# A change to a kernel

A Trainium2 kernel in raw Bass. Each change is traced through the code before it is run; then its result is given, and at the end why.

## The inputs

From the reference program:

~~~python
kernel_name = 'mk_hybrid_d2_jaxref_r8_ac4a48'
~~~

The reference program's inputs, by name, type and shape:

~~~text
L0_attn_a_x: float32 [1, 2048, 128]
L0_attn_a_Wk: float32 [128, 128]
L0_attn_a_Wq: float32 [128, 128]
L0_attn_a_Wv: float32 [128, 128]
L0_attn_a_Wu: float32 [128, 128]
L0_attn_a_bu: float32 [128]
L0_attn_b_norm_g: float32 [128]
L0_attn_b_norm_b: float32 [128]
L0_attn_b_in_proj_w: float32 [512, 128]
L0_attn_b_conv_w: float32 [256, 4]
L0_attn_b_conv_b: float32 [256]
L0_attn_b_x_proj_w: float32 [40, 256]
L0_attn_b_dt_proj_w: float32 [256, 8]
L0_attn_b_dt_proj_b: float32 [256]
L0_attn_b_log_A: float32 [256, 16]
L0_attn_b_Dp: float32 [256]
L0_attn_b_out_proj_w: float32 [128, 256]
L0_ffn_w12: float32 [8, 512, 128]
L0_ffn_w3: float32 [8, 128, 256]
L0_ffn_gate_w: float32 [8, 128]
L1_attn_a_Wq: float32 [128, 128]
L1_attn_a_Wk: float32 [128, 128]
L1_attn_a_Wv: float32 [128, 128]
L1_attn_a_Wo: float32 [128, 128]
L1_attn_a_bo: float32 [128]
L1_attn_b_W_in: float32 [384, 128]
L1_attn_b_W_out: float32 [128, 128]
L1_attn_b_W_g1: float32 [128, 128]
L1_attn_b_W_g2: float32 [128, 128]
L1_attn_b_ln_w: float32 [128]
L1_ffn_gate_w: float32 [16, 128]
L1_ffn_e_bias: float32 [16]
L1_ffn_gate_proj: float32 [16, 64, 128]
L1_ffn_up_proj: float32 [16, 64, 128]
L1_ffn_down_proj: float32 [16, 128, 64]
L1_ffn_shared_gate_w: float32 [64, 128]
L1_ffn_shared_up_w: float32 [64, 128]
L1_ffn_shared_down_w: float32 [128, 64]
~~~

## The kernel

This version passes the check below. Parts that the changes do not touch are left out, as marked.

~~~python
from contextlib import ExitStack
import numpy as np
import concourse.bass as bass
from concourse import mybir
ALU = mybir.AluOpType
ACT = mybir.ActivationFunctionType
F32 = mybir.dt.float32
BF16 = mybir.dt.bfloat16
F32R = mybir.dt.float32r
U32 = mybir.dt.uint32
AX_X = mybir.AxisListType.X
P = 128
T = 2048
NT = T // P
CH = 512
NC_ = T // CH
TPC = CH // P
EPS = 1e-5
# ... lines 19 to 21 left out
DI, DS, DCONV, DTR = 256, 16, 4, 8
ND = DI // P
E1, I1, GROUPS, TOPG, TOP1 = 16, 64, 4, 2, 4
SCALING = 2.5
LEVELS = 7
class Line:
    def __init__(self, sem):
        self.sem, self.n = sem, 0
    def mark(self, ins):
        self.n += 1
        ins.then_inc(self.sem, 1)
    def wait(self, eng):
        eng.wait_ge(self.sem, self.n)
    def after(self, eng, ins):
        self.mark(ins)
        self.wait(eng)
class Core:
    def __init__(self, nc, ctx):
        self.nc, self.ctx = nc, ctx
        self.w = {}
        self.stage_sems = []
        self.dve_line = Line(self.sem("dve_line"))
        self.act_line = Line(self.sem("act_line"))
    def sem(self, name):
        self.stage_sems.append(self.nc.alloc_semaphore(name=name))
        return self.stage_sems[-1]
    def sb(self, name, shape, dt=F32):
        return self.ctx.enter_context(self.nc.sbuf_tensor(name, shape, dt))
# ... lines 50 to 53 left out
def tile_of(a, t):
    return a[:, t * P:(t + 1) * P]
class LayerNorm:
    def __init__(self, core, ctx, name, src, out, outT, gain=None, shift=None, banks=(0, 1), high=None):
        nc = core.nc
        self.core, self.src, self.out, self.outT = core, src, out, outT
        self.high = high
        self.gain, self.shift, self.banks = gain, shift, banks
        def sb(n, shape):
            return ctx.enter_context(nc.sbuf_tensor(f"{name}_{n}", shape, F32))
        self.stats = sb("stats", [P, NT, 6])
        self.mv = sb("mv", [P, NT, 2])
        self.veps = sb("veps", [P, NT])
        self.root = sb("root", [P, NT])
        self.warm = sb("warm", [P, 1])
# ... lines 69 to 71 left out
        self.rstd = sb("rstd", [P, NT])
        self.var_ready = core.sem(f"{name}_var_ready")
        self.rooted = core.sem(f"{name}_rooted")
        self.normed = core.sem(f"{name}_normed")
        self.turned = core.sem(f"{name}_turned")
        self.T_ready = core.sem(f"{name}_T_ready")
    def vector(self, dve, after_norm=lambda i: None, after_stats=lambda i: None):
        nc, line = self.core.nc, self.core.dve_line
        for i, part in enumerate(self.parts):
# ... lines 81 to 100 left out
    def scalar(self, act, after_root=lambda i: None):
        nc = self.core.nc
        self.core.act_line.after(act, nc.scalar.activation(self.warm[:], self.core.one[:], ACT.Sqrt))
        for i, part in enumerate(self.parts):
            act.wait_ge(self.var_ready, i + 1)
            nc.scalar.activation(self.root[:, part], self.veps[:, part], ACT.Sqrt).then_inc(self.rooted, 1)
            after_root(i)
            if self.outT is not None:
                self.copy_turned(act, range(part.start // TPC, part.stop // TPC))
    def copy_turned(self, act, chunks):
        nc = self.core.nc
        for c in chunks:
            act.wait_ge(self.turned, c + 1)
            bank = self.core.ps[:, self.banks[c % 2], :]
# ... lines 115 to 123 left out
    def tensor(self, pe, then=lambda c: None):
        nc, core = self.core.nc, self.core
        for c in range(NC_):
            if c >= 2:
                pe.wait_ge(self.T_ready, c - 1)
            for k in range(TPC):
                pe.wait_ge(self.normed, c * TPC + k + 1)
                last = nc.tensor.transpose(core.ps[:, self.banks[c % 2], k * P:(k + 1) * P],
                                           self.out[:, c * TPC + k, :], core.ident[:])
            last.then_inc(self.turned, 1)
            for done in {0: (0,), 1: (), NC_ - 1: (NC_ - 2, NC_ - 1)}.get(c, (c - 1,)):
                then(done)
class SplitRows:
    def __init__(self, core, ctx, tag, units, width):
        nc = core.nc
        self.core = core
        self.x_high = ctx.enter_context(nc.sbuf_tensor(f"{tag}_x_high", [P, T], F32R))
        self.x_low = ctx.enter_context(nc.sbuf_tensor(f"{tag}_x_low", [P, T], F32R))
        self.w_high = ctx.enter_context(nc.sbuf_tensor(f"{tag}_w_high", [P, units, width], F32R))
        self.w_low = ctx.enter_context(nc.sbuf_tensor(f"{tag}_w_low", [P, units, width], F32R))
        self.x_cut = core.sem(f"{tag}_x_cut")
        self.w_rounded = core.sem(f"{tag}_w_rounded")
        self.w_cut = core.sem(f"{tag}_w_cut")
    def round_weight(self, u, weight):
        self.core.nc.scalar.copy(self.w_high[:, u, :], weight).then_inc(self.w_rounded, 1)
    def cut_weight(self, dve, u, weight):
        dve.wait_ge(self.w_rounded, u + 1)
        self.core.nc.vector.tensor_tensor(self.w_low[:, u, :], weight, self.w_high[:, u, :].bitcast(F32),
                                          ALU.subtract).then_inc(self.w_cut, 1)
    def cut_rows(self, dve, c, ln):
        dve.wait_ge(ln.T_ready, c + 1)
        cols = slice(c * CH, (c + 1) * CH)
        self.core.nc.vector.tensor_tensor(self.x_low[:, cols], self.core.xnT[:, cols],
                                          self.x_high[:, cols].bitcast(F32), ALU.subtract).then_inc(self.x_cut, 1)
    def matmul(self, bank, u, cols, chunk):
        nc = self.core.nc
# ... lines 160 to 165 stand in the diff
    NPART, KROWS = 3, 6 * HD
    HALF = P // 2
    ROWS = HALF + KROWS + NPART
    QPARTS = ((0, 3), (0, 2), (0, 1))
    KTIMES = (3, 2, 1)
    RING = 4
# ... lines 172 to 176 left out
    S_BANK, S_RING, O_BANK = 4, 3, 7
    VROWS = 2 * HD
    with ExitStack() as ctx:
        def sb(name, shape, dt=F32):
            return ctx.enter_context(nc.sbuf_tensor(name, shape, dt))
        xn, xnT = core.xn, core.xnT
        ln = LayerNorm(core, ctx, "ln_a", core.x, xn, xnT)
# ... lines 184 to 188 left out
        probs = sb("probs", [P, RING, T])
# ... lines 190 to 238 left out
        block = ctx.enter_context(nc.Block())
# ... lines 240 to 465 left out
            def body(j, units, first=False):
                for us in range(units):
                    if us % NT == 2 and not (first and us == 2):
                        evacuate(j * NBUF + (us // NT - 1))
                    unit(j, us, first and us < RING)
# ... lines 471 to 476 left out
        def _(dve):
# ... lines 478 to 481 left out
            for which in range(2):
                base = 3 * NC_ * which
                for step in range(3):
                    for c in range(NC_):
                        cols = slice(c * CH, (c + 1) * CH)
                        rest, (p0, p1, p2) = whole[which][:, cols], (parts[:, which, p, cols] for p in range(NPART))
                        if step == 0:
                            dve.wait_ge(first_parts, which * NC_ + c + 1)
                            ins = nc.vector.tensor_tensor(rest, rest, p0, ALU.subtract)
# ... lines 491 to 532 left out
    nc, line = core.nc, core.dve_line
    ne = scores.shape[-1]
    kth = top8[:, :, k - 1:k].to_broadcast([P, NT, ne])
    line.mark(nc.vector.tensor_tensor(work["gt"][:], scores, kth, ALU.is_gt))
    line.after(dve, nc.vector.tensor_tensor(work["eq"][:], scores, kth, ALU.is_equal))
    line.mark(nc.vector.tensor_tensor_scan(out=work["nth"][:].rearrange("p t e -> p (t e)"),
                                           data0=keep[:].rearrange("p t e -> p (t e)"),
                                           data1=work["eq"][:].rearrange("p t e -> p (t e)"),
                                           initial=0.0, op0=ALU.mult, op1=ALU.add))
    line.after(dve, nc.vector.tensor_reduce(work["above"][:], work["gt"][:], AX_X, ALU.add))
    line.after(dve, nc.vector.tensor_scalar(work["room"][:], work["above"][:], -1.0, float(k), ALU.mult, ALU.add))
    line.after(dve, nc.vector.tensor_tensor(work["nth"][:], work["nth"][:],
                                            work["room"][:].unsqueeze(2).to_broadcast([P, NT, ne]), ALU.is_le))
    line.after(dve, nc.vector.tensor_tensor(work["nth"][:], work["nth"][:], work["eq"][:], ALU.mult))
    line.after(dve, nc.vector.tensor_tensor(work["sel"][:], work["gt"][:], work["nth"][:], ALU.add))
# ... lines 548 to 550 left out
    UNITS = E0 * NH
    UP, DOWN = 0, 4
    with ExitStack() as ctx:
        def sb(name, shape, dt=F32):
            return ctx.enter_context(nc.sbuf_tensor(f"{tag}_{name}", shape, dt))
        cut = SplitRows(core, ctx, tag, E0, 2 * H0)
        ln = LayerNorm(core, ctx, f"ln_{tag}", core.x, core.xn, core.xnT, banks=(4, 5), high=cut.x_high)
        xnT = core.xnT
        AHEAD = 4
        scores = sb("scores", [P, NT, E0])
        top8 = sb("top8", [P, NT, 8])
        keep = sb("keep", [P, NT, E0])
        work = {n: sb(n, [P, NT, E0]) for n in ("gt", "eq", "nth", "sel")}
        work.update({n: sb(n, [P, NT]) for n in ("above", "room")})
        expd = sb("expd", [P, NT, E0])
        probs = sb("probs", [P, NT, E0])
        total = sb("total", [P, NT])
        gate = [sb(f"gate{i}", [P, CH]) for i in range(2)]
        hidden = [sb(f"hidden{i}", [P, NH, CH]) for i in range(2)]
        scored = core.sem(f"{tag}_scored")
        exp_in = core.sem(f"{tag}_exp_in")
        exp_out = core.sem(f"{tag}_exp_out")
        up_done = core.sem(f"{tag}_up")
        gate_done = core.sem(f"{tag}_gate")
        hidden_done = core.sem(f"{tag}_hidden")
        down_done = core.sem(f"{tag}_down")
        added = core.sem(f"{tag}_added")
        block = ctx.enter_context(nc.Block())
# ... lines 579 to 581 left out
            def up(j, u, chunk):
                e, half = u // NH, u % NH
                if isinstance(j, int) and half == 0:
                    pe.wait_ge(cut.w_cut, e + 1)
                if not (isinstance(j, int) and u < 2):
                    pe.wait_ge(hidden_done, j * UNITS + (u - 1))
                for k in range(2):
                    col = (k * NH + half) * P
                    cut.matmul(core.ps[:, UP + 2 * (u % 2) + k, :], e, slice(col, col + P), chunk).then_inc(up_done, 1)
# ... lines 591 to 600 left out
            def body(j, chunk):
                for e in range(E0):
                    for half in range(NH):
                        if e or not isinstance(j, int):
                            up(j, e * NH + half, chunk)
                    if e:
                        down(j, e - 1)
                down(j, E0 - 1)
# ... lines 609 to 626 left out
            def silu(j, units):
                for u in units:
                    act.wait_ge(up_done, j * (2 * UNITS) + (2 * u + 1))
                    if not (isinstance(j, int) and u < 2):
                        act.wait_ge(hidden_done, j * UNITS + (u - 1))
                    nc.scalar.activation(gate[u % 2][:], core.ps[:, UP + 2 * (u % 2), :], ACT.Silu).then_inc(gate_done, 1)
# ... lines 633 to 647 left out
            def multiply(j, u):
                dve.wait_ge(gate_done, j * UNITS + (u + 1))
                dve.wait_ge(up_done, j * (2 * UNITS) + (2 * u + 2))
                e = u // NH
                if not (isinstance(j, int) and e < 2) and u % NH == 0:
                    dve.wait_ge(down_done, j * E0 + (e - 1))
                nc.vector.tensor_tensor(hidden[e % 2][:, u % NH, :], gate[u % 2][:], core.ps[:, UP + 2 * (u % 2) + 1, :],
                                        ALU.mult).then_inc(hidden_done, 1)
# ... lines 656 to 660 left out
            def cut_rows(i):
                if i:
                    cut.cut_rows(dve, 0, ln)
# ... lines 664 to 677 left out
            line.after(dve, nc.vector.tensor_tensor(expd[:], expd[:], work["sel"][:], ALU.mult))
# ... lines 679 to 711 left out
        def sb(name, shape, dt=F32):
            return ctx.enter_context(nc.sbuf_tensor(f"s_{name}", shape, dt))
        delta = [sb(f"delta{d}", [P, T]) for d in range(ND)]
        xn2 = delta[0][:].rearrange("p (t d) -> p t d", d=P)
        xnT = core.xnT
# ... lines 717 to 721 left out
        xs = [sb(f"xs{d}", [P, T]) for d in range(ND)]
# ... lines 723 to 774 left out
        UNITS = DS * ND
        block = ctx.enter_context(nc.Block())
# ... lines 777 to 785 left out
            def body(j, cols):
                for s in range(DS):
                    if not (isinstance(j, int) and s < B_RING):
                        sp.wait_ge(dbx_done, j * UNITS + (s - B_RING + 1) * ND)
                    sp.dma_start(b_rows[s % B_RING][:],
                                 b_dram[s:s + 1, cols].to_broadcast([P, CH])).then_inc(b_loaded[s % B_RING], 16)
# ... lines 792 to 1062 left out
def linear_attention(core):
    nc, w = core.nc, core.w
    SCALE = float(HD) ** -0.5 / P
    with ExitStack() as ctx:
        def sb(name, shape, dt=F32):
            return ctx.enter_context(nc.sbuf_tensor(f"l_{name}", shape, dt))
        ln = LayerNorm(core, ctx, "ln_l", core.x, core.xn, core.xnT)
        xnT = core.xnT
# ... lines 1071 to 1088 left out
        turned = core.sem("l_turned")
# ... lines 1090 to 1096 left out
        added = core.sem("l_added")
        bias_added = core.sem("l_bias")
        block = ctx.enter_context(nc.Block())
        @block.gpsimd
        def _(pool):
            core.loaded(pool, "bo")
            pool.wait_ge(ln.normed, NT)
            for t in range(NT):
                nc.gpsimd.tensor_tensor(core.x[:, t, :], core.x[:, t, :], w["bo"][:], ALU.add).then_inc(bias_added, 1)
# ... lines 1106 to 1155 left out
        def _(act):
# ... lines 1157 to 1175 left out
        def _(dve):
# ... lines 1177 to 1181 left out
            for g in range(NC_):
                dve.wait_ge(qv_done, 2 * g + 1)
                src = core.ps[:, 6, :].rearrange("p (k d) -> p k d", d=P)
                cols = slice(g * TPC, (g + 1) * TPC)
                line.after(dve, nc.vector.tensor_reduce(q_max[:, cols], src, AX_X, ALU.max))
                nc.vector.tensor_tensor(q_tok[:, cols, :], src, q_max[:, cols].unsqueeze(2).to_broadcast([P, TPC, P]),
                                        ALU.subtract).then_inc(q_shifted, 1)
            for g in range(NC_):
                dve.wait_ge(q_exp, g + 1)
                cols = slice(g * TPC, (g + 1) * TPC)
                line.mark(nc.vector.tensor_reduce(q_sum[:, cols], q_tok[:, cols, :], AX_X, ALU.add))
            line.wait(dve)
            line.after(dve, nc.vector.reciprocal(q_sum[:], q_sum[:]))
            dve.wait_ge(k_exp, 1)
            line.after(dve, nc.vector.reciprocal(k_max[:], k_sum[:]))
# ... lines 1197 to 1202 left out
            for t in range(NT):
                if t % TPC == 0:
                    dve.wait_ge(out_done, t // TPC + 1)
                nc.vector.scalar_tensor_tensor(out=core.x[:, t, :],
                                               in0=core.ps[:, 4 + t // TPC, (t % TPC) * P:(t % TPC + 1) * P],
                                               scalar=q_sum[:, t:t + 1], in1=core.x[:, t, :],
                                               op0=ALU.mult, op1=ALU.add).then_inc(added, 1)
            dve.wait_ge(added, NT)
def experts_top4(core, tag):
    nc, w = core.nc, core.w
# ... lines 1213 to 1397 stand in the diff
        def sb(name, shape, dt=F32):
            return ctx.enter_context(nc.sbuf_tensor(f"g_{name}", shape, dt))
        ln = LayerNorm(core, ctx, "ln_g", core.x, core.xn, core.xnT)
        xnT = core.xnT
        qT = sb("qT", [P, T])
        fT = sb("fT", [P, T])
# ... lines 1404 to 1409 left out
        gate = sb("gate", [P, NT, P])
# ... lines 1411 to 1414 left out
        o_gated, o_normed, o_T = core.xn, k_tok, kd[0]
        ln_o = LayerNorm(core, ctx, "ln_go", o_gated, o_normed, o_T[:], w["ln_w"][:], None)
# ... lines 1417 to 1425 left out
        turned = core.sem("g_turned")
# ... lines 1427 to 1432 left out
        added = core.sem("g_added")
        block = ctx.enter_context(nc.Block())
# ... lines 1435 to 1441 left out
        def _(pool):
# ... lines 1443 to 1453 left out
        def _(pe):
# ... lines 1455 to 1457 left out
            for name in ("lg", "q", "g1", "v", "gate"):
                for c in range(NC_):
# ... lines 1460 to 1465 left out
                    bank = core.ps[:, 4 + n % 4, :]
# ... lines 1467 to 1556 left out
        def _(dve):
# ... lines 1558 to 1566 left out
            def take(step):
                for g in range(NC_):
# ... lines 1569 to 1571 left out
                    if step == 0:
                        ins = nc.vector.tensor_tensor(dst, src, core.ident[:].unsqueeze(1).to_broadcast([P, TPC, P]),
# ... lines 1574 to 1606 left out
            for t in range(1, NT):
# ... lines 1608 to 1612 left out
                else:
                    dve.wait_ge(state_done, t - 1)
                    ins = nc.vector.scalar_tensor_tensor(out=states[:, t, :], in0=states[:, t - 1, :],
# ... lines 1616 to 1670 left out
def constants():
# ... lines 1672 to 1677 left out
    earlier = np.tril(np.ones((GROUPS, GROUPS), np.float32), -1)
    return {"pick": pick, "masks": np.stack(masks, 1).astype(np.int32),
            "earlier": np.broadcast_to(earlier.reshape(1, -1), (P, GROUPS * GROUPS))}
def stack(nc, x, out, weights, ident, stages):
    with ExitStack() as ctx:
        core = Core(nc, ctx)
        core.ps = ctx.enter_context(nc.psum_tensor("ps", [P, 8, CH], F32))
        core.x = core.sb("x_res", [P, NT, P])
        core.xn = core.sb("xn", [P, NT, P])
        core.xnT = core.sb("xnT", [P, T])
        core.ident = core.sb("ident", [P, P])
        core.one = core.sb("one", [P, 1])
        core.o_zeroed = core.sem("o_zeroed")
        x_loaded, out_stored = core.sem("x_loaded"), core.sem("out_stored")
        w_loaded = {}
        for name, ap in weights.items():
            core.w[name] = core.sb(f"w_{name}", list(ap.shape), ap.dtype)
            w_loaded[name] = core.sem(f"loaded_{name}")
        def loaded(eng, *names):
            for n in names:
                eng.wait_ge(w_loaded[n], 16)
# ... lines 1699 to 1701 left out
        core.loaded = loaded
        core.load_weights = load_weights
        with nc.Block() as block:
            @block.vector
            def _(dve):
                core.dve_line.after(dve, nc.vector.memset(core.one[:], 1.0))
            @block.sync
            def _(sp):
                sp.dma_start(core.ident[:], ident).then_inc(x_loaded, 16)
                sp.dma_start(core.x[:], x[0].rearrange("(t p) d -> p t d", p=P)).then_inc(x_loaded, 16)
# ... lines 1712 to 1718 stand in the diff
            @block.sync
            def _(sp):
                sp.dma_start(out[0].rearrange("(t p) d -> p t d", p=P), core.x[:]).then_inc(out_stored, 16)
                sp.wait_ge(out_stored, 16)
                for name in weights:
                    sp.wait_ge(w_loaded[name], 16)
STAGES = ((softmax_attention,), (experts_top2, "e1"), (selective_scan,), (experts_top2, "e2"),
          (linear_attention,), (experts_top4, "m1"), (gated_linear_attention,), (experts_top4, "m2"))
def kernel(**inputs):
# ... lines 1728 to 1731 left out
    def given(name, a):
        a = np.ascontiguousarray(a)
        arrays[name] = a
        return nc.dram_tensor(name, a.shape, mybir.dt.from_np(a.dtype), kind="ExternalInput").ap()
    x = given("x_dram", inputs["L0_attn_a_x"])
    ident = given("ident_dram", np.eye(P, dtype=np.float32))
    for name, (source, layout) in WEIGHTS.items():
        sources = (source,) if isinstance(source, str) else source
# ... lines 1740 to 1742 left out
    out = nc.dram_tensor("out_dram", (1, T, P), F32, kind="ExternalOutput").ap()
# ... lines 1744 to 1746 left out
~~~

## The check

Each version is built for the chip and then run in the instruction-level simulator with its race detector on. The run must end, and the outputs must be finite and agree with the reference within bounds. A version can fail by a data race, a semaphore race, a deadlock, NaN or inf, wrong values, a read of memory that it has not written, or a refusal by the build. The simulator fills memory that was never written with NaN and refuses most reads of bytes that still belong to an earlier tile.

## Change 1, to the kernel above

~~~diff
--- before.py
+++ after.py
@@ -160,6 +160,67 @@
         nc.tensor.matmul(bank, self.w_high[:, u, cols], self.x_high[:, chunk], start=True, stop=False)
         nc.tensor.matmul(bank, self.w_low[:, u, cols], self.x_high[:, chunk], start=False, stop=False)
         return nc.tensor.matmul(bank, self.w_high[:, u, cols], self.x_low[:, chunk], start=False, stop=True)
+class ChunkNorm:
+    def __init__(self, core, ctx, name, src, out, outT, bank, high, low):
+        nc = core.nc
+        self.core, self.src, self.out, self.outT = core, src, out, outT
+        self.bank, self.high, self.low = bank, high, low
+        def sb(n, shape):
+            return ctx.enter_context(nc.sbuf_tensor(f"{name}_{n}", shape, F32))
+        self.stats = sb("stats", [P, NT, 6])
+        self.mv = sb("mv", [P, NT, 2])
+        self.veps = sb("veps", [P, NT])
+        self.power = sb("power", [P, TPC])
+        self.rstd = sb("rstd", [P, NT])
+        self.power_set = core.sem(f"{name}_power_set")
+        self.var_ready = core.sem(f"{name}_var_ready")
+        self.rooted = core.sem(f"{name}_rooted")
+        self.normed = core.sem(f"{name}_normed")
+        self.turned = core.sem(f"{name}_turned")
+        self.T_ready = core.sem(f"{name}_T_ready")
+        self.x_cut = core.sem(f"{name}_x_cut")
+    def stat_rows(self, dve, c):
+        nc, line = self.core.nc, self.core.dve_line
+        tiles = range(c * TPC, (c + 1) * TPC)
+        for t in tiles:
+            line.mark(nc.vector.bn_stats(self.stats[:, t, :], self.src[:, t, :]))
+        line.wait(dve)
+        for t in tiles:
+            line.mark(nc.vector.bn_aggr(self.mv[:, t, :], self.stats[:, t, :]))
+        line.wait(dve)
+        part = slice(c * TPC, (c + 1) * TPC)
+        nc.vector.tensor_scalar(self.veps[:, part], self.mv[:, part, 1], EPS, None, ALU.add).then_inc(self.var_ready, 1)
+    def set_power(self, pool):
+        self.core.nc.gpsimd.memset(self.power[:], -0.5).then_inc(self.power_set, 1)
+        pool.wait_ge(self.power_set, 1)
+    def root(self, pool, c):
+        part = slice(c * TPC, (c + 1) * TPC)
+        pool.wait_ge(self.var_ready, c + 1)
+        self.core.nc.gpsimd.tensor_tensor(self.rstd[:, part], self.veps[:, part], self.power[:],
+                                          ALU.pow).then_inc(self.rooted, 1)
+    def norm_rows(self, dve, c):
+        dve.wait_ge(self.rooted, c + 1)
+        for t in range(c * TPC, (c + 1) * TPC):
+            self.core.nc.vector.tensor_scalar(self.out[:, t, :], self.src[:, t, :], self.mv[:, t, 0:1],
+                                              self.rstd[:, t:t + 1], ALU.subtract, ALU.mult).then_inc(self.normed, 1)
+    def turn(self, pe, c):
+        nc, core = self.core.nc, self.core
+        for k in range(TPC):
+            pe.wait_ge(self.normed, c * TPC + k + 1)
+            last = nc.tensor.transpose(core.ps[:, self.bank, k * P:(k + 1) * P], self.out[:, c * TPC + k, :],
+                                       core.ident[:])
+        last.then_inc(self.turned, 1)
+    def copy_turned(self, act, c):
+        nc = self.core.nc
+        act.wait_ge(self.turned, c + 1)
+        bank, cols = self.core.ps[:, self.bank, :], slice(c * CH, (c + 1) * CH)
+        nc.scalar.copy(self.high[:, cols], bank)
+        nc.scalar.copy(self.outT[:, cols], bank).then_inc(self.T_ready, 1)
+    def cut_rows(self, dve, c):
+        cols = slice(c * CH, (c + 1) * CH)
+        dve.wait_ge(self.T_ready, c + 1)
+        self.core.nc.vector.tensor_tensor(self.low[:, cols], self.core.ps[:, self.bank, :],
+                                          self.high[:, cols].bitcast(F32), ALU.subtract).then_inc(self.x_cut, 1)
 def softmax_attention(core):
     nc, w = core.nc, core.w
     SCALE = float(HD) ** -0.5
@@ -1213,185 +1274,322 @@
     PAIRS = E1 // 2
     UNITS = PAIRS + 1
     PG = E1 // GROUPS
-    UP, DOWN, S_BANK = 0, 4, 7
+    SETS, P_RING = 3, 6
+    DOWN, SCRATCH = 2 * SETS, 2 * SETS + 1
+    LAST = NC_ * UNITS
     with ExitStack() as ctx:
         def sb(name, shape, dt=F32):
             return ctx.enter_context(nc.sbuf_tensor(f"{tag}_{name}", shape, dt))
-        ln = LayerNorm(core, ctx, f"ln_{tag}", core.x, core.xn, core.xnT, banks=(4, 5))
+        cut = SplitRows(core, ctx, tag, UNITS, 2 * P)
         xnT = core.xnT
+        ln = ChunkNorm(core, ctx, f"ln_{tag}", core.x, core.xn, xnT, SCRATCH, cut.x_high, cut.x_low)
         scores = sb("scores", [P, NT, E1])
         choice = sb("choice", [P, NT, E1])
         tmp_scores = sb("tmp_scores", [P, NT, E1])
         top8 = sb("top8", [P, NT, 8])
-        keep = sb("keep", [P, NT, E1])
-        work = {n: sb(n, [P, NT, E1]) for n in ("gt", "eq", "nth", "sel")}
-        work.update({n: sb(n, [P, NT]) for n in ("above", "room")})
-        hi = sb("hi", [P, NT * GROUPS, 2])
-        lo = sb("lo", [P, NT * GROUPS, 2])
-        g_best = sb("g_best", [P, NT * GROUPS])
-        g_next = sb("g_next", [P, NT * GROUPS])
-        g_low = sb("g_low", [P, NT * GROUPS])
-        g_beats = sb("g_beats", [P, NT * GROUPS, GROUPS])
-        g_ties = sb("g_ties", [P, NT * GROUPS, GROUPS])
-        g_rank = sb("g_rank", [P, NT * GROUPS])
-        probs = sb("probs", [P, NT, E1 + 1])
-        total = sb("total", [P, NT])
-        gate = [sb(f"gate{i}", [P, CH]) for i in range(2)]
-        hidden = [sb(f"hidden{i}", [P, CH]) for i in range(2)]
+        keep = sb("keep", [P, TPC, E1])
+        gt, eq, nth, sel = (sb(n, [P, TPC, E1]) for n in ("gt", "eq", "nth", "sel"))
+        above, room, total = (sb(n, [P, TPC]) for n in ("above", "room", "total"))
+        hi, lo = (sb(n, [P, TPC * GROUPS, 2]) for n in ("hi", "lo"))
+        g_best, g_next, g_low, g_rank = (sb(n, [P, TPC * GROUPS]) for n in ("g_best", "g_next", "g_low", "g_rank"))
+        g_beats, g_ties = (sb(n, [P, TPC, GROUPS, GROUPS]) for n in ("g_beats", "g_ties"))
+        probs = sb("probs", [P, NT, E1])
+        probsT = sb("probsT", [E1, CH])
+        spread = [sb(f"spread{i}", [P, CH]) for i in range(P_RING)]
+        gate = [sb(f"gate{i}", [P, CH]) for i in range(SETS)]
+        hidden = [sb(f"hidden{i}", [P, CH]) for i in range(SETS)]
+        warm = sb("warm", [P, 1])
+        pd = nc.dram_tensor(f"{tag}_probs_dram", (NC_, E1, CH), F32).ap()
         scored = core.sem(f"{tag}_scored")
         tanh_done = core.sem(f"{tag}_tanh")
+        probs_ready = core.sem(f"{tag}_probs_ready")
+        probs_turned = core.sem(f"{tag}_probs_turned")
+        probs_copied = core.sem(f"{tag}_probs_copied")
+        probs_stored = core.sem(f"{tag}_probs_stored")
+        spread_loaded = [core.sem(f"{tag}_spread_loaded{i}") for i in range(P_RING)]
         up_done = core.sem(f"{tag}_up")
         gate_done = core.sem(f"{tag}_gate")
+        scaled = core.sem(f"{tag}_scaled")
         hidden_done = core.sem(f"{tag}_hidden")
         down_done = core.sem(f"{tag}_down")
         added = core.sem(f"{tag}_added")
         block = ctx.enter_context(nc.Block())
-        def experts(u):
-            return 2 if u < PAIRS else 1
-        ADDS = (2 * PAIRS + 1) * TPC
+        def rows_of(u):
+            return P if u else I1
+        @block.sync
+        def _(sp):
+            for c in range(NC_):
+                sp.wait_ge(probs_copied, c + 1)
+                sp.dma_start(pd[c], probsT[:]).then_inc(probs_stored, 16)
+                sp.wait_ge(probs_stored, 16 * (c + 1))
+                for pair in range(PAIRS):
+                    m = c * PAIRS + pair
+                    if m >= P_RING:
+                        sp.wait_ge(scaled, m - P_RING + 1)
+                    for i in range(2):
+                        sp.dma_start(spread[m % P_RING][i * I1:(i + 1) * I1, :],
+                                     pd[c, 2 * pair + i:2 * pair + i + 1, :].to_broadcast([I1, CH])).then_inc(
+                                         spread_loaded[m % P_RING], 16)
+        @block.gpsimd
+        def _(pool):
+            ln.set_power(pool)
+            ln.root(pool, 0)
+            ln.root(pool, 1)
+            for g in range(LAST):
+                c, u = g // UNITS, g % UNITS
+                if u:
+                    m = c * PAIRS + u - 1
+                    pool.wait_ge(gate_done, g + 1)
+                    pool.wait_ge(spread_loaded[m % P_RING], 32 * (m // P_RING + 1))
+                    nc.gpsimd.tensor_tensor(gate[g % SETS][:], gate[g % SETS][:], spread[m % P_RING][:],
+                                            ALU.mult).then_inc(scaled, 1)
+                if u == 7 and c + 2 < NC_:
+                    ln.root(pool, c + 2)
         @block.tensor
         def _(pe):
-            core.loaded(pe, "gate1", "w_up1", "w_down1", "sh_up", "sh_down")
-            def up(j, u, chunk):
-                if not (isinstance(j, int) and u < 2):
-                    pe.wait_ge(hidden_done, j * UNITS + (u - 1))
+            def score(c):
+                pe.wait_ge(ln.T_ready, c + 1)
+                if c:
+                    pe.wait_ge(ln.x_cut, c + 1)
+                bank = SCRATCH if c else DOWN
+                for k in range(TPC):
+                    last = nc.tensor.matmul(core.ps[:, bank, k * E1:(k + 1) * E1], tile_of(xnT, c * TPC + k),
+                                            w["gate1"][:], start=True, stop=True)
+                last.then_inc(scored, 1)
+            def turn_probs(c):
+                pe.wait_ge(probs_ready, c + 1)
+                if c == 0:
+                    pe.wait_ge(ln.x_cut, 1)
+                for k in range(TPC):
+                    last = nc.tensor.transpose(core.ps[0:E1, SCRATCH, k * P:(k + 1) * P], probs[:, c * TPC + k, :],
+                                               core.ident[:])
+                last.then_inc(probs_turned, 1)
+            def up(g):
+                c, u = g // UNITS, g % UNITS
+                cols = slice(c * CH, (c + 1) * CH)
+                if g >= SETS:
+                    pe.wait_ge(hidden_done, g - SETS + 1)
+                if u == 0:
+                    pe.wait_ge(ln.x_cut, c + 1)
+                if c == 0:
+                    pe.wait_ge(cut.w_cut, 1 + (u + 1) // 2)
                 for k in range(2):
-                    weight = w["w_up1"][:, u, k, :] if u < PAIRS else w["sh_up"][:, k, :]
-                    nc.tensor.matmul(core.ps[:, UP + 2 * (u % 2) + k, :], weight, chunk,
-                                     start=True, stop=True).then_inc(up_done, 1)
-            def down(j, u):
-                pe.wait_ge(hidden_done, j * UNITS + (u + 1))
-                if isinstance(j, int) and u == 1:
+                    cut.matmul(core.ps[:, 2 * (g % SETS) + k, :], u, slice(k * P, (k + 1) * P), cols).then_inc(up_done, 1)
+            def down(g):
+                c, u = g // UNITS, g % UNITS
+                pe.wait_ge(hidden_done, g + 1)
+                if u == 0 and c == 0:
                     pe.wait_ge(tanh_done, 1)
-                elif not isinstance(j, int) or u > 1:
-                    pe.wait_ge(added, j * ADDS + max(u - 1, 0) * 2 * TPC)
+                elif u == 0:
+                    pe.wait_ge(added, c)
                 for k in range(TPC):
-                    for i in range(experts(u)):
-                        part = slice(I1 * i, I1 * (i + 1))
-                        weight = w["w_down1"][part, u, :] if u < PAIRS else w["sh_down"][:]
-                        last = nc.tensor.matmul(core.ps[:, DOWN + 2 * (u % 2) + i, k * P:(k + 1) * P],
-                                                hidden[u % 2][part, k * P:(k + 1) * P], weight, start=True, stop=True)
+                    weight = w["w_down1"][:, u - 1, :] if u else w["sh_down"][:]
+                    last = nc.tensor.matmul(core.ps[:, DOWN, k * P:(k + 1) * P],
+                                            hidden[g % SETS][0:rows_of(u), k * P:(k + 1) * P], weight,
+                                            start=u == 0 and k == 0,
+                                            stop=u == UNITS - 1 and k == TPC - 1)
                 last.then_inc(down_done, 1)
-            def body(j, chunk):
-                for u in range(UNITS):
-                    if u >= 2 or not isinstance(j, int):
-                        up(j, u, chunk)
-                    if u:
-                        down(j, u - 1)
-                down(j, UNITS - 1)
-            def start(c):
-                pe.wait_ge(ln.T_ready, c + 1)
-                for t in range(c * TPC, (c + 1) * TPC):
-                    last = nc.tensor.matmul(core.ps[:, S_BANK, t * E1:(t + 1) * E1], tile_of(xnT, t), w["gate1"][:],
-                                            start=True, stop=True)
-                if c == 0:
-                    for u in range(2):
-                        up(0, u, xnT[:, 0:CH])
-                if c == NC_ - 1:
-                    last.then_inc(scored, 1)
-            ln.tensor(pe, start)
-            body(0, xnT[:, 0:CH])
-            with pe.Fori(1, NC_) as j:
-                body(j, xnT[:, bass.ds(j * CH, CH)])
+            core.loaded(pe, "gate1", "w_down1", "sh_down")
+            ln.turn(pe, 0)
+            score(0)
+            up(0)
+            turn_probs(0)
+            for g in range(1, SETS):
+                up(g)
+            for g in range(LAST):
+                c, u = g // UNITS, g % UNITS
+                if g == 1:
+                    pe.wait_ge(probs_copied, 1)
+                    ln.turn(pe, 1)
+                    score(1)
+                if u == 7 and c + 1 < NC_:
+                    turn_probs(c + 1)
+                if u == 8 and c + 2 < NC_:
+                    pe.wait_ge(probs_copied, c + 2)
+                    ln.turn(pe, c + 2)
+                if u == 0 and c and c + 1 < NC_:
+                    score(c + 1)
+                down(g)
+                if g + SETS < LAST:
+                    up(g + SETS)
         @block.scalar
         def _(act):
-            def silu(j, units):
-                for u in units:
-                    act.wait_ge(up_done, j * (2 * UNITS) + (2 * u + 1))
-                    if not (isinstance(j, int) and u < 2):
-                        act.wait_ge(hidden_done, j * UNITS + (u - 1))
-                    nc.scalar.activation(gate[u % 2][:], core.ps[:, UP + 2 * (u % 2), :],
-                                         ACT.Silu).then_inc(gate_done, 1)
-            ln.scalar(act)
-            act.wait_ge(scored, 1)
-            nc.scalar.activation(scores[:], core.ps[:, S_BANK, 0:NT * E1].rearrange("p (t e) -> p t e", e=E1),
-                                 ACT.Tanh, scale=0.5).then_inc(tanh_done, 1)
-            silu(0, range(UNITS))
-            with act.Fori(1, NC_) as j:
-                silu(j, range(UNITS))
+            def tanh(c):
+                act.wait_ge(scored, c + 1)
+                bank = SCRATCH if c else DOWN
+                nc.scalar.activation(scores[:, c * TPC:(c + 1) * TPC, :],
+                                     core.ps[:, bank, 0:TPC * E1].rearrange("p (t e) -> p t e", e=E1),
+                                     ACT.Tanh, scale=0.5).then_inc(tanh_done, 1)
+            def silu(g):
+                u = g % UNITS
+                act.wait_ge(up_done, 2 * g + 1)
+                if g >= SETS:
+                    act.wait_ge(hidden_done, g - SETS + 1)
+                nc.scalar.activation(gate[g % SETS][0:rows_of(u), :], core.ps[0:rows_of(u), 2 * (g % SETS), :],
+                                     ACT.Silu).then_inc(gate_done, 1)
+            def copy_probs(c):
+                act.wait_ge(probs_turned, c + 1)
+                if c:
+                    act.wait_ge(probs_stored, 16 * c)
+                nc.scalar.copy(probsT[:], core.ps[0:E1, SCRATCH, :]).then_inc(probs_copied, 1)
+            core.act_line.after(act, nc.scalar.activation(warm[:], core.one[:], ACT.Silu))
+            core.loaded(act, "w_up1")
+            core.loaded(act, "sh_up")
+            nc.scalar.copy(cut.w_high[:, 0, :], w["sh_up"][:].rearrange("p k d -> p (k d)")).then_inc(cut.w_rounded, 1)
+            for i in range(PAIRS // 2):
+                nc.scalar.copy(cut.w_high[:, 1 + 2 * i:3 + 2 * i, :],
+                               w["w_up1"][:, 2 * i:2 * i + 2, :, :].rearrange("p u k d -> p u (k d)")).then_inc(
+                                   cut.w_rounded, 1)
+            ln.copy_turned(act, 0)
+            tanh(0)
+            for g in range(LAST):
+                c, u = g // UNITS, g % UNITS
+                silu(g)
+                if g == 0:
+                    copy_probs(0)
+                if g == SETS:
+                    ln.copy_turned(act, 1)
+                    tanh(1)
+                if u == 0 and c:
+                    copy_probs(c)
+                if u == 1 and c and c + 1 < NC_:
+                    ln.copy_turned(act, c + 1)
+                if u == 2 and c and c + 1 < NC_:
+                    tanh(c + 1)
         @block.vector
         def _(dve):
             line = core.dve_line
-            def multiply(j, u):
-                dve.wait_ge(gate_done, j * UNITS + (u + 1))
-                dve.wait_ge(up_done, j * (2 * UNITS) + (2 * u + 2))
-                if not (isinstance(j, int) and u < 2):
-                    dve.wait_ge(down_done, j * UNITS + (u - 1))
-                nc.vector.tensor_tensor(hidden[u % 2][:], gate[u % 2][:],
-                                        core.ps[:, UP + 2 * (u % 2) + 1, :], ALU.mult).then_inc(hidden_done, 1)
+            def multiply(g):
+                c, u = g // UNITS, g % UNITS
+                rows = slice(0, rows_of(u))
+                if u:
+                    dve.wait_ge(scaled, c * PAIRS + u)
+                else:
+                    dve.wait_ge(gate_done, g + 1)
+                dve.wait_ge(up_done, 2 * g + 2)
+                if g >= SETS:
+                    dve.wait_ge(down_done, g - SETS + 1)
+                nc.vector.tensor_tensor(hidden[g % SETS][rows, :], gate[g % SETS][rows, :],
+                                        core.ps[rows, 2 * (g % SETS) + 1, :], ALU.mult).then_inc(hidden_done, 1)
+            def add(c):
+                dve.wait_ge(down_done, (c + 1) * UNITS)
+                xs = core.x[:, c * TPC:(c + 1) * TPC, :]
+                nc.vector.tensor_tensor(xs, xs, core.ps[:, DOWN, :].rearrange("p (k d) -> p k d", d=P),
+                                        ALU.add).then_inc(added, 1)
+            def cut_shared():
+                dve.wait_ge(cut.w_rounded, 1)
+                nc.vector.tensor_tensor(cut.w_low[:, 0, :], w["sh_up"][:].rearrange("p k d -> p (k d)"),
+                                        cut.w_high[:, 0, :].bitcast(F32), ALU.subtract).then_inc(cut.w_cut, 1)
+            def cut_weights():
+                for i in range(PAIRS // 2):
+                    dve.wait_ge(cut.w_rounded, i + 2)
+                    nc.vector.tensor_tensor(cut.w_low[:, 1 + 2 * i:3 + 2 * i, :],
+                                            w["w_up1"][:, 2 * i:2 * i + 2, :, :].rearrange("p u k d -> p u (k d)"),
+                                            cut.w_high[:, 1 + 2 * i:3 + 2 * i, :].bitcast(F32),
+                                            ALU.subtract).then_inc(cut.w_cut, 1)
+            def rate_groups(c):
+                part = slice(c * TPC, (c + 1) * TPC)
+                if c == 0:
+                    core.loaded(dve, "e_bias", "earlier")
+                dve.wait_ge(tanh_done, c + 1)
+                line.after(dve, nc.vector.tensor_scalar(scores[:, part, :], scores[:, part, :], 0.5, 0.5, ALU.mult, ALU.add))
+                line.after(dve, nc.vector.tensor_tensor(choice[:, part, :], scores[:, part, :],
+                                                        w["e_bias"][:].unsqueeze(1).to_broadcast([P, TPC, E1]), ALU.add))
+                quads = choice[:, part, :].rearrange("p t (g i k) -> p (t g) i k", g=GROUPS, k=2)
+                line.mark(nc.vector.tensor_tensor(hi[:], quads[:, :, :, 0], quads[:, :, :, 1], ALU.max))
+                line.after(dve, nc.vector.tensor_tensor(lo[:], quads[:, :, :, 0], quads[:, :, :, 1], ALU.min))
+                line.mark(nc.vector.tensor_tensor(g_best[:], hi[:, :, 0], hi[:, :, 1], ALU.max))
+                line.mark(nc.vector.tensor_tensor(g_next[:], hi[:, :, 0], hi[:, :, 1], ALU.min))
+                line.after(dve, nc.vector.tensor_tensor(g_low[:], lo[:, :, 0], lo[:, :, 1], ALU.max))
+                line.after(dve, nc.vector.tensor_tensor(g_next[:], g_next[:], g_low[:], ALU.max))
+                line.after(dve, nc.vector.tensor_tensor(g_best[:], g_best[:], g_next[:], ALU.add))
+            def rank_groups(c):
+                best = g_best[:].rearrange("p (t g) -> p t g", g=GROUPS)
+                other = best.unsqueeze(2).to_broadcast([P, TPC, GROUPS, GROUPS])
+                mine = best.unsqueeze(3).to_broadcast([P, TPC, GROUPS, GROUPS])
+                line.mark(nc.vector.tensor_tensor(g_beats[:], other, mine, ALU.is_gt))
+                line.after(dve, nc.vector.tensor_tensor(g_ties[:], other, mine, ALU.is_equal))
+                earlier = w["earlier"][:].unsqueeze(1).to_broadcast([P, TPC, GROUPS * GROUPS])
+                ties = g_ties[:].rearrange("p t g h -> p t (g h)")
+                line.after(dve, nc.vector.tensor_tensor(ties, ties, earlier, ALU.mult))
+                line.after(dve, nc.vector.tensor_tensor(g_beats[:], g_beats[:], g_ties[:], ALU.add))
+                line.after(dve, nc.vector.tensor_reduce(g_rank[:], g_beats[:].rearrange("p t g h -> p (t g) h"), AX_X,
+                                                        ALU.add))
+                line.after(dve, nc.vector.tensor_scalar(g_rank[:], g_rank[:], float(TOPG), None, ALU.is_lt))
+            def find_best(c):
+                part = slice(c * TPC, (c + 1) * TPC)
+                line.after(dve, nc.vector.tensor_tensor(
+                    tmp_scores[:, part, :].rearrange("p t (g k) -> p (t g) k", g=GROUPS),
+                    choice[:, part, :].rearrange("p t (g k) -> p (t g) k", g=GROUPS),
+                    g_rank[:].unsqueeze(2).to_broadcast([P, TPC * GROUPS, PG]), ALU.mult))
+                for t in range(c * TPC, (c + 1) * TPC):
+                    line.mark(nc.vector.max(top8[:, t, :], tmp_scores[:, t, :]))
+                line.wait(dve)
+                kth = top8[:, part, TOP1 - 1:TOP1].to_broadcast([P, TPC, E1])
+                line.mark(nc.vector.tensor_tensor(gt[:], tmp_scores[:, part, :], kth, ALU.is_gt))
+                line.after(dve, nc.vector.tensor_tensor(eq[:], tmp_scores[:, part, :], kth, ALU.is_equal))
+            def select(c):
+                line.mark(nc.vector.tensor_tensor_scan(out=nth[:].rearrange("p t e -> p (t e)"),
+                                                       data0=keep[:].rearrange("p t e -> p (t e)"),
+                                                       data1=eq[:].rearrange("p t e -> p (t e)"),
+                                                       initial=0.0, op0=ALU.mult, op1=ALU.add))
+                line.after(dve, nc.vector.tensor_reduce(above[:], gt[:], AX_X, ALU.add))
+                line.after(dve, nc.vector.tensor_scalar(room[:], above[:], -1.0, float(TOP1), ALU.mult, ALU.add))
+                line.after(dve, nc.vector.tensor_tensor(nth[:], nth[:], room[:].unsqueeze(2).to_broadcast([P, TPC, E1]),
+                                                        ALU.is_le))
+                line.after(dve, nc.vector.tensor_tensor(nth[:], nth[:], eq[:], ALU.mult))
+                line.after(dve, nc.vector.tensor_tensor(sel[:], gt[:], nth[:], ALU.add))
+            def weigh(c):
+                part = slice(c * TPC, (c + 1) * TPC)
+                line.after(dve, nc.vector.tensor_tensor(gt[:], scores[:, part, :], sel[:], ALU.mult))
+                line.after(dve, nc.vector.tensor_reduce(total[:], gt[:], AX_X, ALU.add))
+                line.after(dve, nc.vector.tensor_scalar(total[:], total[:], 1e-20, 1.0 / SCALING, ALU.add, ALU.mult))
+                line.after(dve, nc.vector.reciprocal(total[:], total[:]))
+                nc.vector.tensor_tensor(probs[:, part, :], gt[:], total[:].unsqueeze(2).to_broadcast([P, TPC, E1]),
+                                        ALU.mult).then_inc(probs_ready, 1)
             line.after(dve, nc.vector.memset(keep[:], 1.0))
             line.mark(nc.vector.memset(keep[:, :, 0:1], 0.0))
-            line.mark(nc.vector.memset(probs[:, :, E1:E1 + 1], 1.0))
-            ln.vector(dve)
-            core.loaded(dve, "e_bias", "earlier")
-            dve.wait_ge(tanh_done, 1)
-            line.after(dve, nc.vector.tensor_scalar(scores[:], scores[:], 0.5, 0.5, ALU.mult, ALU.add))
-            line.after(dve, nc.vector.tensor_tensor(choice[:], scores[:],
-                                                    w["e_bias"][:].unsqueeze(1).to_broadcast([P, NT, E1]), ALU.add))
-            quads = choice[:].rearrange("p t (g i k) -> p (t g) i k", g=GROUPS, k=2)
-            line.mark(nc.vector.tensor_tensor(hi[:], quads[:, :, :, 0], quads[:, :, :, 1], ALU.max))
-            line.after(dve, nc.vector.tensor_tensor(lo[:], quads[:, :, :, 0], quads[:, :, :, 1], ALU.min))
-            line.mark(nc.vector.tensor_tensor(g_best[:], hi[:, :, 0], hi[:, :, 1], ALU.max))
-            line.mark(nc.vector.tensor_tensor(g_next[:], hi[:, :, 0], hi[:, :, 1], ALU.min))
-            line.after(dve, nc.vector.tensor_tensor(g_low[:], lo[:, :, 0], lo[:, :, 1], ALU.max))
-            line.after(dve, nc.vector.tensor_tensor(g_next[:], g_next[:], g_low[:], ALU.max))
-            line.after(dve, nc.vector.tensor_tensor(g_best[:], g_best[:], g_next[:], ALU.add))
-            mine = g_best[:].unsqueeze(2).to_broadcast([P, NT * GROUPS, GROUPS])
-            for g in range(GROUPS):
-                of_group = g_best[:].rearrange("p (t g) -> p t g", g=GROUPS)
-                mine = of_group[:, :, g:g + 1].to_broadcast([P, NT, GROUPS])
-                beats = g_beats[:].rearrange("p (t g) h -> p t g h", g=GROUPS)[:, :, g, :]
-                ties = g_ties[:].rearrange("p (t g) h -> p t g h", g=GROUPS)[:, :, g, :]
-                line.mark(nc.vector.tensor_tensor(beats, of_group, mine, ALU.is_gt))
-                line.mark(nc.vector.tensor_tensor(ties, of_group, mine, ALU.is_equal))
-            line.wait(dve)
-            earlier = w["earlier"][:].unsqueeze(1).to_broadcast([P, NT, GROUPS * GROUPS])
-            ties = g_ties[:].rearrange("p (t g) h -> p t (g h)", g=GROUPS)
-            line.after(dve, nc.vector.tensor_tensor(ties, ties, earlier, ALU.mult))
-            line.after(dve, nc.vector.tensor_tensor(g_beats[:], g_beats[:], g_ties[:], ALU.add))
-            line.after(dve, nc.vector.tensor_reduce(g_rank[:], g_beats[:], AX_X, ALU.add))
-            line.after(dve, nc.vector.tensor_scalar(g_rank[:], g_rank[:], float(TOPG), None, ALU.is_lt))
-            line.after(dve, nc.vector.tensor_tensor(
-                tmp_scores[:].rearrange("p t (g k) -> p (t g) k", g=GROUPS),
-                choice[:].rearrange("p t (g k) -> p (t g) k", g=GROUPS),
-                g_rank[:].unsqueeze(2).to_broadcast([P, NT * GROUPS, PG]), ALU.mult))
-            for u in range(2):
-                multiply(0, u)
-            for t in range(NT):
-                line.mark(nc.vector.max(top8[:, t, :], tmp_scores[:, t, :]))
-            line.wait(dve)
-            pick_top(core, dve, tmp_scores[:], top8, keep, work, TOP1)
-            line.after(dve, nc.vector.tensor_tensor(work["gt"][:], scores[:], work["sel"][:], ALU.mult))
-            line.after(dve, nc.vector.tensor_reduce(total[:], work["gt"][:], AX_X, ALU.add))
-            line.after(dve, nc.vector.tensor_scalar(total[:], total[:], 1e-20, None, ALU.add))
-            line.after(dve, nc.vector.reciprocal(total[:], total[:]))
-            line.after(dve, nc.vector.tensor_scalar(total[:], total[:], SCALING, None, ALU.mult))
-            line.after(dve, nc.vector.tensor_tensor(probs[:, :, 0:E1], work["gt"][:],
-                                                    total[:].unsqueeze(2).to_broadcast([P, NT, E1]), ALU.mult))
-            def add(j, u):
-                for i in range(experts(u)):
-                    e = 2 * u + i
-                    if i == 0:
-                        dve.wait_ge(down_done, j * UNITS + (u + 1))
-                    for k in range(TPC):
-                        if e:
-                            dve.wait_ge(added, j * ADDS + ((e - 1) * TPC + k + 1))
-                        t = j * TPC + k
-                        xs = core.x[:, bass.ds(t, 1), :].rearrange("p t d -> p (t d)")
-                        nc.vector.scalar_tensor_tensor(out=xs, in0=core.ps[:, DOWN + 2 * (u % 2) + i, k * P:(k + 1) * P],
-                                                       scalar=probs[:, bass.ds(t, 1), e], in1=xs,
-                                                       op0=ALU.mult, op1=ALU.add).then_inc(added, 1)
-            def body(j):
-                for u in range(UNITS):
-                    if u >= 2 or not isinstance(j, int):
-                        multiply(j, u)
-                    if u:
-                        add(j, u - 1)
-                add(j, UNITS - 1)
-            body(0)
-            with dve.Fori(1, NC_) as j:
-                body(j)
-            dve.wait_ge(added, NC_ * ADDS)
+            ln.stat_rows(dve, 0)
+            ln.norm_rows(dve, 0)
+            cut_shared()
+            ln.cut_rows(dve, 0)
+            rate_groups(0)
+            rank_groups(0)
+            find_best(0)
+            select(0)
+            weigh(0)
+            multiply(0)
+            cut_weights()
+            ln.stat_rows(dve, 1)
+            ln.norm_rows(dve, 1)
+            ln.cut_rows(dve, 1)
+            for g in range(LAST):
+                c, u = g // UNITS, g % UNITS
+                if g:
+                    multiply(g)
+                if u == 0 and c:
+                    add(c - 1)
+                if c + 1 < NC_:
+                    if u == 1:
+                        rate_groups(c + 1)
+                    elif u == 2:
+                        rank_groups(c + 1)
+                    elif u == 3:
+                        find_best(c + 1)
+                    elif u == 4:
+                        select(c + 1)
+                    elif u == 5:
+                        dve.wait_ge(probs_ready, c + 1)
+                        weigh(c + 1)
+                if c + 2 < NC_:
+                    if u == 6:
+                        ln.stat_rows(dve, c + 2)
+                    elif u == 7:
+                        ln.norm_rows(dve, c + 2)
+                    elif u == 8:
+                        ln.cut_rows(dve, c + 2)
+            add(NC_ - 1)
+            dve.wait_ge(added, NC_)
 def gated_linear_attention(core):
     nc, w = core.nc, core.w
     with ExitStack() as ctx:
@@ -1712,7 +1910,7 @@
                 sp.wait_ge(x_loaded, 32)
         core.stage_sems = []
         for i, (build, *args) in enumerate(stages):
-            if i == len(STAGES) // 2 - 1:
+            if i in (3, 6):
                 core.clear_sems()
             build(core, *args)
         with nc.Block() as block:
~~~

### Trace

1. Hunks in order.
 - Hunk 1 adds `ChunkNorm`: `stats`, `mv`, `veps`, `power`, `rstd`, seven semaphores, one PSUM bank, and a Pool `ALU.pow`.
 - Hunk 2 rewrites `experts_top4`. Up-projections use banks 0 to 5 (three sets), `DOWN`=6, `SCRATCH`=7, with split F32R operands. There is a DRAM tensor `pd`, six `spread` slots, and three `gate` and `hidden` slots. All 36 units are unrolled.
 - Hunk 3 clears semaphores at stages 3 and 6. The old expression gave 8 // 2 - 1 = 3.

2. Chunk norm. `stat_rows` waits for `bn_stats`, then for `bn_aggr`, then writes `veps` and raises `var_ready`. Pool `root(c)` waits for `c + 1`, reads `veps` and `power` (SBUF, [128,4]), and writes `rstd`; `norm_rows` waits for `rooted`. `set_power` waits for its own memset. (var+EPS)^-0.5 is the right value. The Trainium skill does not say whether Pool's elementwise form takes `pow`, so that stays a residual build risk.

3. Transposed copies. ACT writes `high`, then `outT`, and only the second copy raises `T_ready`. Is `high` complete by then? The skill's PSUM page gives ScalarE a strict FIFO queue, so the second copy follows the first. `cut_rows` has one PSUM input and one SBUF input, which is legal for VectorE. `up` with u=0 waits for `x_cut`, which follows `T_ready`, so both halves exist before the matmul.

4. Weight halves. `w_cut` is 1 after `cut_shared` and 2 to 5 after the pairs. `up` requires `1 + (u + 1) // 2`: u=0 gives 1, u=1 and 2 give 2, u=3 gives 3, u=8 gives 5. Pair i fills units 1+2i and 2+2i, so the counts match. The shapes also match: two 128-wide parts make `2 * P`, and `w_up1` slices become [128,2,256].

5. Start-up, chunk 0. PE does `turn(0)` and `score(0)` into bank 6, then `up(0)`, then `turn_probs(0)`. ACT does five weight copies, `copy_turned(0)`, `tanh(0)`, `silu(0)` and `copy_probs(0)`. DVE goes through `weigh(0)` to `multiply(0)`, which needs `gate_done` 1 and `up_done` 2, both from work that PE and ACT reach. `turn_probs(0)` needs `probs_ready` 1, raised before `multiply(0)`. Pool is held in `root(1)` until `stat_rows(1)`; DVE needs no scaled gate before that point, since unit 0 takes the `gate_done` branch. No cycle here.

6. Chunk 1 entry. Could DVE's `ln.cut_rows(dve, 1)` lock? It needs `T_ready` 2, which ACT gives after `silu(3)`. `silu(3)` needs `up_done` 7 and `hidden_done` 1. PE issues `up(3)` after `down(0)`, which needs hidden 1 and tanh 1. PE at g=1 then waits for `probs_copied` 1, given after `silu(0)`, and turns tiles 4 to 7, already normalised. `score(1)` waits for `x_cut` 2, and `tanh(1)` follows. The order closes without needing hidden 2.

7. Middle trip, g=5 to 12. DVE raises `probs_ready` 2 at g=5. At g=7 PE overwrites bank 7 in `turn_probs(1)`; that count lies behind `tanh_done` 2, so the scores were read. At g=8 PE waits for `probs_copied` 2, which ACT issues after `silu(9)`. `up(9)` was issued at PE g=6, and `silu(9)` needs hidden 7, from `multiply(6)`. `turn(2)` needs `normed` 12: `stat_rows(2)` is at DVE g=6, Pool `root(2)` follows its g=7 product, and `norm_rows(2)` is at DVE g=7. ACT copies chunk 2 after `silu(10)`; `up(10)` was issued at PE g=7 and needs hidden 8, from `multiply(7)`. DVE g=8 does `multiply(8)` before `cut_rows(2)`, so `down(8)` is free to run. At g=9 `score(2)` follows `x_cut` 3. `tanh(2)` follows `silu(11)`, which needs hidden 9, already given. DVE g=10 can then rate chunk 2. No cycle.

8. Last chunks. g=17 turns chunk 3 after `probs_copied` 3, and `score(3)` comes at g=18. `turn_probs(3)` is at g=25, after DVE g=23 raises `probs_ready` 4. ACT copies it after `silu(27)`; `up(27)` was issued at PE g=24. No wait remains for a chunk 4, because `c + 1 < NC_` and `c + 2 < NC_` guard it.

9. Up, gate and hidden slots. `up(g)` waits for hidden g-2, so `multiply(g-3)` has read its bank. That multiply itself followed `silu(g-3)`, directly or through Pool. `silu(g)` has the same wait before reusing `gate`. `multiply(g)` waits for `down_done` g-2 before reusing `hidden`. Unit 0 writes and reads only 64 rows; later units rewrite all 128 before Pool reads them. No stale half-tile is read.

10. Spread ring. Two DMAs add 32 to a slot's semaphore, and Pool waits for `32 * (m // P_RING + 1)`. Slot reuse at m=6 waits for `scaled` 1, after Pool consumed m=0, so a later pair cannot fill an earlier count. `pd[c]` is read after `probs_stored` 16(c+1). `probsT` is rewritten only after 16c. For g=10, m=8: slot 2, count 64, `scaled` 9 all agree.

11. Does accumulation in bank 6 lose columns, with `start=u == 0 and k == 0` covering only the first 128? The skill's PSUM page says such a matmul clears written-bits across the whole 2 KiB bank for the quadrants it writes. All four outputs use 128 partitions, so k=1 to 3 find clear bits and overwrite, and units 1 to 8 add. `score(0)`'s data is read first through `tanh_done` 1; later groups wait for `added` c. `add(c-1)` waits for 9c downs, and its wait precedes PE's `down(9c)`.

12. Routing. `other[t,g,h]` is best[h] and `mine` is best[g], matching the removed loop's comparison and the (g h) layout of `earlier`. `keep` covers four tiles and restarts each 16. The normaliser (total+1e-20)/2.5, inverted, equals the old result. Weighting each 64-row half before a 128-row contraction sums both experts. The 4-D views have three free dims.

13. Scratch reuse on DVE: `find_best(c+1)` overwrites `gt`, read by the final product of `weigh(c)`. Is that read past? Later DVE operations, with line waits in `stat_rows` or `rate_groups`, have completed on the same in-order queue. `total` additionally has `dve.wait_ge(probs_ready, c + 1)`. This closes.

14. Semaphores and space. The stage makes 28 semaphores, hence the extra clear; the clear routine's lines are left out. `dve_line` and `x_loaded` precede `core.stage_sems = []`, so they are not in the reset list. New SBUF is led by 16 KiB of rows, 18 KiB of weights and 12 KiB of spread; the full total cannot be formed from the printed lines.

15. No fault is found. The riskiest access is the reuse of bank 7 among transposes, scores and probabilities; `pe.wait_ge(probs_copied, c + 2)` and `pe.wait_ge(ln.x_cut, c + 1)` close it. Pool `pow` and the unseen clear are the residual doubts. The forecast is a pass.

Verdict before the run: it passes the check (chance of passing: 83 in 100).

### Result

The version passed the check. It also gave the right result on a Trainium2 chip.

## Why change 1 passed

A near version failed with a data race:

~~~text
PsumBankConflict: PSUM bank conflict (core 0): DVE READ(ps) and the earlier Activation READ(ps) both use PSUM bank 7, partitions 0-31, and nothing orders them: the earlier instruction is Activation instruction #1528 and engine DVE is only synchronized with Activation instructions through #1527.
Prior Instruction I-11836 : ACT TensorCopy out=[dt.float32@xnT_set:[[2048, 128], [1, 512]]] in=[dt.float32@ps_set+3584:[[4096, 128], [1, 512]]]  update:S[ln_m1_T_ready]++1
[cut]
~~~

From that version to this one:

~~~diff
--- before.py
+++ after.py
@@ -178,5 +178,4 @@
         self.normed = core.sem(f"{name}_normed")
         self.turned = core.sem(f"{name}_turned")
-        self.high_ready = core.sem(f"{name}_high_ready")
         self.T_ready = core.sem(f"{name}_T_ready")
         self.x_cut = core.sem(f"{name}_x_cut")
@@ -216,9 +215,9 @@
         act.wait_ge(self.turned, c + 1)
         bank, cols = self.core.ps[:, self.bank, :], slice(c * CH, (c + 1) * CH)
-        nc.scalar.copy(self.high[:, cols], bank).then_inc(self.high_ready, 1)
+        nc.scalar.copy(self.high[:, cols], bank)
         nc.scalar.copy(self.outT[:, cols], bank).then_inc(self.T_ready, 1)
     def cut_rows(self, dve, c):
         cols = slice(c * CH, (c + 1) * CH)
-        dve.wait_ge(self.high_ready, c + 1)
+        dve.wait_ge(self.T_ready, c + 1)
         self.core.nc.vector.tensor_tensor(self.low[:, cols], self.core.ps[:, self.bank, :],
                                           self.high[:, cols].bitcast(F32), ALU.subtract).then_inc(self.x_cut, 1)
@@ -1388,5 +1387,6 @@
                     last = nc.tensor.matmul(core.ps[:, DOWN, k * P:(k + 1) * P],
                                             hidden[g % SETS][0:rows_of(u), k * P:(k + 1) * P], weight,
-                                            start=u == 0, stop=u == UNITS - 1)
+                                            start=u == 0 and k == 0,
+                                            stop=u == UNITS - 1 and k == TPC - 1)
                 last.then_inc(down_done, 1)
             core.loaded(pe, "gate1", "w_down1", "sh_down")
~~~

The easiest place to break was bank 7 (`SCRATCH`) in `ChunkNorm`. ACT reads it twice, for `high` and then `outT`, and DVE reads it in `cut_rows`. The line that keeps them apart is `dve.wait_ge(self.T_ready, c + 1)`: the increment sits on the second ACT copy, so DVE starts only after both ACT reads of the bank.

The near version put an increment `high_ready` on the first copy and let `cut_rows` wait for that. The data in `high` was then ready, but the second copy could still be reading bank 7. The message names that pair: the prior instruction is the ACT copy into `xnT_set` from `ps_set+3584` that raises `ln_m1_T_ready`, and DVE was synchronized only through the instruction before it. Offset 3584 is 7 × 512, bank 7.

The deciding rule is in the PSUM page and the message alike: two engines may not use one bank and quadrant at once, reads against reads included.

The same diff also narrowed `start` to `u == 0 and k == 0`. By the PSUM page each start clears bits over the whole 2 KiB bank, so with four starts, columns 0 to 383 would likely lose unit 0's (shared expert's) share at the next unit; not run alone.

The trace in hindsight. Steps 3 and 15 decided it, though only in part. Step 3 asked whether `high` was complete and closed on the ACT queue order; it never asked whether DVE's read of bank 7 could overlap ACT's second read, which is the real risk that `T_ready` closes. Step 15 named bank 7 reuse but credited `probs_copied` and `x_cut`, not `T_ready`. Step 11 closed the accumulation risk correctly.

Step 14 counts right: "28 semaphores". `ChunkNorm` makes 7, `SplitRows` 3, and the stage 18 (12 names plus 6 `spread_loaded`), which is 28.

The pass settles the doubts over Pool `pow`, the unseen clear and space. Steps 2 and 14 rested on these.

To carry over. When two engines read one PSUM bank, check that the later reader waits for the last of the earlier engine's reads of that bank, not just for the data it needs.
